# A change to a kernel

A Trainium2 kernel in Tile for eight cores. Each change is traced through the code before it is run; then its result is given, and at the end why.

## The inputs

From the reference program:

~~~python
kernel_name = 'mk_macaron_d1_jaxref_r8_261d13'
~~~

The reference program's inputs, by name, type and shape, before any split over the cores:

~~~text
L0_attn_resid: bfloat16 [4, 1024, 128]
L0_attn_W_Q: bfloat16 [128, 16, 64]
L0_attn_W_K: bfloat16 [128, 16, 64]
L0_attn_W_V: bfloat16 [128, 16, 64]
L0_attn_W_out: bfloat16 [64, 16, 128]
L0_attn_b_out: bfloat16 [128]
L0_ffn_wqkv: bfloat16 [2, 128, 1536]
L0_ffn_q_scale: bfloat16 [2, 64]
L0_ffn_k_scale: bfloat16 [2, 64]
L0_ffn_wo: bfloat16 [2, 512, 128]
L0_ffn_ln_g: bfloat16 [2, 128]
L0_ffn_ln_b: bfloat16 [2, 128]
L0_ffn_w1: bfloat16 [2, 128, 682]
L0_ffn_b1: bfloat16 [2, 682]
L0_ffn_w2: bfloat16 [2, 341, 128]
L0_ffn_b2: bfloat16 [2, 128]
~~~

## The kernel

This version passes the check below.

~~~python
import math
import numpy as np
import ml_dtypes
import concourse.bass as bass
import concourse.tile as tile
from concourse import mybir
from concourse.replica_groups import get_cc_xor_peer_info
from concourse.libnrt import (
    get_dma_mask_from_physical,
    logical_to_physical_core_id,
    CoreAddress,
)
BF = mybir.dt.bfloat16
F32 = mybir.dt.float32
AF = mybir.ActivationFunctionType
OP = mybir.AluOpType
ET = mybir.EngineType
T = 580
OFF = 444
HEADS = 8
CHUNKS = [(0, 324), (324, 256)]
TILES = [(0, 68, 0, 68)] + [(4 + 64 * (m - 1), 128, 4 + 64 * m, 64) for m in range(1, 9)]
BLOCKS = [(0, 68)] + [(68 + 128 * i, 128) for i in range(4)]
HT = [(0, 128), (128, 128), (256, 85)]
def input_shard_spec():
    return {}
def _tables():
    half = np.arange(0, 64, 2, dtype=np.float64)
    inv = 1.0 / 10000.0 ** (half / 64)
    t = np.arange(T, dtype=np.float64)
    fr = t[None, :] * inv[:, None]
    base = (half + 0.4 * 64) / (1.4 * 64)
    power = (t - 288) / 32.0
    sc = base[:, None] ** power[None, :]
    c, s = np.cos(fr), np.sin(fr)
    tab = np.stack([c * sc, s * sc, c / sc, s / sc], 0)
    tab = np.tile(tab[:, None], (1, 4, 1, 1)).reshape(4, 128, T)
    return np.ascontiguousarray(tab.transpose(1, 0, 2)).astype(np.float32)
class K:
    def __init__(self, tc, ins, outs):
        self.tc, self.nc, self.ins, self.outs = tc, tc.nc, ins, outs
def kernel(tc, ins, outs):
    nc = tc.nc
    A = lambda n: ins[n]
    resid = A("L0_attn_resid")
    out = outs[0]
    from contextlib import ExitStack
    with ExitStack() as st:
        cp = st.enter_context(tc.tile_pool(name="const", bufs=1))
        wk = st.enter_context(tc.tile_pool(name="work", bufs=2))
        ps = st.enter_context(tc.tile_pool(name="psum", bufs=1, space=bass.MemoryType.PSUM))
        TSET = {AF.Ln: "natural_log_exp_and_others", AF.Exp: "natural_log_exp_and_others",
                AF.Gelu: "gelu_and_others"}
        tstate = {"set": None, "pre": None, "users": []}
        def nosync(inst, to, why):
            tc.add_manual_dep(
                inst.ins,
                to.ins.name,
                mybir.DependencyInfo(
                    mybir.DependencyClass.NoSync, mybir.DependencyReason.DATA
                ),
                reason=why,
            )
        def actf(dst, src, func, **kw):
            ts = TSET.get(func)
            if ts is not None and ts != tstate["set"]:
                pre = nc.scalar.preload_act_table_set(ts)
                for u in tstate["users"]:
                    nosync(pre, u, "activation table order")
                if tstate["pre"] is not None:
                    nosync(pre, tstate["pre"], "activation table order")
                tstate.update(set=ts, pre=pre, users=[])
            i = nc.scalar.activation(dst, src, func, **kw)
            if ts is not None:
                nosync(i, tstate["pre"], "activation table order")
                tstate["users"].append(i)
            return i
        pid = nc.partition_id()
        hf = nc.snap(pid % 2)
        roff = nc.snap((pid // 2) * 1024 + hf * OFF)
        coff = nc.snap(hf * OFF)
        def const_np(eng, arr, name):
            d = nc.inline_tensor(arr.astype(ml_dtypes.bfloat16), name=name)
            t = cp.tile(list(arr.shape), BF, name=name + "_sb")
            eng.dma_start(out=t[:], in_=d[tuple(slice(None) for _ in arr.shape)])
            return t
        eye = np.eye(128)
        p = np.arange(128)
        blk = (p[:, None] // 32 == p[None, :] // 32).astype(np.float64)
        c64 = np.arange(64)
        band = ((c64[None, :] <= p[:, None]) & (p[:, None] <= 64 + c64[None, :])).astype(np.float64)
        band = (band - 1.0) * 1e30
        c68 = np.arange(68)
        band0 = np.zeros((128, 68))
        band0[:68] = (p[:68, None] <= c68[None, :]) & (c68[None, :] - p[:68, None] <= 64)
        band0 = (band0 - 1.0) * 1e30
        tri = (p[:, None] <= p[None, :]).astype(np.float64)
        mkl = np.zeros((128, 4, 128))
        mkr = np.zeros((128, 4, 132))
        for rr in range(4):
            for h in range(4):
                for k in range(32):
                    mkl[32 * h + k, rr, 32 * rr + k] = 1.0
                    mkr[32 * h + k, rr, 0:64] = band[32 * rr + k]
                    mkr[32 * h + k, rr, 64:132] = band0[32 * rr + k]
        allc = np.concatenate(
            [eye, eye - 1.0 / 128, np.full((128, 128), 1.0 / 128), blk, tri,
             mkl.reshape(128, 512), mkr.reshape(128, 528)], 1
        )
        xt = cp.tile([128, 5, 128], BF, name="xt")
        rf = resid[:, :, :].rearrange("b s d -> (b s) d")
        nc.sync.dma_start(
            out=xt[:, 1:5, :],
            in_=rf[bass.ds(roff + 68, 512), :].rearrange("(b p) d -> p b d", p=128),
        )
        cc_ = const_np(nc.scalar, allc, "consts")
        nc.sync.dma_start(out=xt[0:68, 0, :], in_=rf[bass.ds(roff, 68), :])
        wqkv = cp.tile([128, 2, 1536], BF, name="wqkv")
        nc.scalar.dma_start(out=wqkv[:, 0, :], in_=A("L0_ffn_wqkv")[0, :, :])
        vec = cp.tile([128, 128], BF, name="vec")
        nc.vector.memset(vec[:], 0.0)
        nc.sync.dma_start(
            out=vec[0:4, 0:32], in_=A("L0_ffn_q_scale")[:, :].rearrange("l (h d) -> (l h) d", h=2)
        )
        nc.sync.dma_start(
            out=vec[4:8, 0:32], in_=A("L0_ffn_k_scale")[:, :].rearrange("l (h d) -> (l h) d", h=2)
        )
        tabd = nc.inline_tensor(_tables().astype(ml_dtypes.bfloat16), name="rotary_tables")
        tabs = cp.tile([128, 4, T], BF, name="tabs")
        nc.scalar.dma_start(out=tabs[:], in_=tabd[:, :, :])
        nc.sync.dma_start(out=vec[8:10, :], in_=A("L0_ffn_ln_g")[:, :])
        nc.sync.dma_start(out=vec[10:12, :], in_=A("L0_ffn_ln_b")[:, :])
        nc.sync.dma_start(out=vec[12:14, :], in_=A("L0_ffn_b2")[:, :])
        nc.sync.dma_start(out=vec[14:15, :], in_=A("L0_attn_b_out")[:].unsqueeze(0))
        b1v = A("L0_ffn_b1")[:, :].rearrange("l (p n) -> (l p) n", p=2)
        for r4 in range(4):
            nc.sync.dma_start(
                out=vec[16 + 2 * r4 : 18 + 2 * r4, :],
                in_=b1v[r4, 0:256].rearrange("(i j) -> i j", i=2),
            )
        nc.sync.dma_start(out=vec[24:28, 0:85], in_=b1v[:, 256:341])
        w1 = cp.tile([128, 2, 682], BF, name="w1")
        nc.scalar.dma_start(out=w1[:], in_=A("L0_ffn_w1")[:, :, :].rearrange("l d n -> d l n"))
        wo = cp.tile([128, 2, 4, 128], BF, name="wo")
        nc.scalar.dma_start(
            out=wo[:], in_=A("L0_ffn_wo")[:, :, :].rearrange("l (c p) n -> p l c n", p=128)
        )
        w2 = cp.tile([128, 2, 3, 128], BF, name="w2")
        for l in range(2):
            nc.sync.dma_start(
                out=w2[:, l, 0:2, :],
                in_=A("L0_ffn_w2")[l, 0:256, :].rearrange("(c p) n -> p c n", p=128),
            )
        nc.sync.dma_start(
            out=w2[0:85, :, 2, :], in_=A("L0_ffn_w2")[:, 256:341, :].rearrange("l p n -> p l n")
        )
        nc.sync.dma_start(out=wqkv[:, 1, :], in_=A("L0_ffn_wqkv")[1, :, :])
        wat = cp.tile([128, 3, 512], BF, name="wat")
        hoff = nc.snap(hf * 512)
        for i, nm in enumerate(("L0_attn_W_Q", "L0_attn_W_K", "L0_attn_W_V")):
            nc.sync.dma_start(
                out=wat[:, i, :],
                in_=A(nm)[:, :, :].rearrange("d h k -> d (h k)")[:, bass.ds(hoff, 512)],
            )
        wout = cp.tile([128, 4, 128], BF, name="wout")
        h8 = nc.snap(hf * 8)
        for j in range(2):
            nc.sync.dma_start(
                out=wout[64 * j : 64 * j + 64, :, :],
                in_=A("L0_attn_W_out")[:, bass.ds(h8, 8), :].rearrange(
                    "c (p j) d -> j c p d", j=2
                )[j],
            )
        IDN = cc_[:, 0:128]
        CEN = cc_[:, 128:256]
        ONE = cc_[:, 256:384]
        BLK = cc_[:, 384:512]
        TRI = cc_[:, 512:640]
        MKL = cc_[:, 640:1152].rearrange("p (r c) -> p r c", r=4)
        MKR = cc_[:, 1152:1680].rearrange("p (r c) -> p r c", r=4)
        fc = cp.tile([128, 2], F32, name="fc")
        nc.vector.memset(fc[:, 0:1], 1e-5)
        nc.vector.memset(fc[:, 1:2], 0.5 * 17 * math.log(2.0))
        IHALF = cp.tile([128, 128], BF, name="ihalf")
        nc.vector.tensor_scalar_mul(IHALF[:], IDN, 0.5)
        def one(tag, name="ps"):
            return ps.tile([128, 512], F32, name=name, tag=tag, bufs=2)
        def sc2(name="sc"):
            return ps.tile([128, 2, 512], F32, name=name, tag="sc", bufs=2)
        nc.vector.tensor_copy(
            vec[0:8, 32:128].rearrange("p (r d) -> p r d", r=3),
            vec[0:8, 0:32].unsqueeze(1).to_broadcast([8, 3, 32]),
        )
        vtb = one("mm")[:].bitcast(BF)
        nc.tensor.transpose(vtb[:, 0:128], vec[:], IDN)
        col = cp.tile([128, 32], F32, name="col")
        nc.vector.tensor_copy(col[:], vtb[:, 0:32])
        lbb = cp.tile([128, 2], BF, name="lbb")
        nc.vector.tensor_copy(lbb[:], vtb[:, 10:12])
        LG = lambda l: col[:, 8 + l : 9 + l]
        B2 = lambda l: col[:, 12 + l : 13 + l]
        BOUT = col[:, 14:15]
        def B1C(l, part, i):
            r = 24 + 2 * l + part if i == 2 else 16 + (l * 2 + part) * 2 + i
            return col[0 : HT[i][1], r : r + 1]
        wqk = cp.tile([128, 2, 2, 2, 2, 4, 32], BF, name="wqk")
        for l in range(2):
            for qk in range(2):
                for half in range(2):
                    src = wqkv[:, l, qk * 512 : qk * 512 + 512].rearrange(
                        "p (g h f d) -> p g h f d", g=2, h=4, f=2
                    )[:, :, :, half, :]
                    e = nc.vector if l == 0 else nc.gpsimd
                    e.tensor_copy(wqk[:, l, qk, :, half, :, :], src)
        w1f = cp.tile([128, 2, 682], BF, name="w1f")
        b1c = cp.tile([128, 2, 6], F32, name="b1c")
        w2h = cp.tile([128, 3, 128], BF, name="w2h")
        b2h = cp.tile([128, 1], F32, name="b2h")
        for l in range(2):
            nc.vector.tensor_scalar_mul(w1f[:, l, :], w1[:, l, :], LG(l))
            pb = one("mm")
            for part in range(2):
                for i, (o, n) in enumerate(HT):
                    c = part * 3 + i
                    nc.tensor.matmul(
                        pb[0:n, c : c + 1],
                        lhsT=w1[:, l, part * 341 + o : part * 341 + o + n],
                        rhs=lbb[:, l : l + 1],
                        start=True,
                        stop=True,
                    )
            for part in range(2):
                for i, (o, n) in enumerate(HT):
                    c = part * 3 + i
                    nc.vector.tensor_tensor(
                        b1c[0:n, l, c : c + 1],
                        pb[0:n, c : c + 1],
                        B1C(l, part, i),
                        OP.add,
                    )
        nc.vector.tensor_scalar_mul(w2h[:, 0:2, :], w2[:, 1, 0:2, :], 0.5)
        nc.vector.tensor_scalar_mul(w2h[0:85, 2, :], w2[0:85, 1, 2, :], 0.5)
        nc.vector.tensor_scalar_mul(b2h[:], B2(1), 0.5)
        tb = cp.tile([128, 2, 2, 2, 2, T], BF, name="tb")
        for l in range(2):
            for qk in range(2):
                g = 8.0 if qk == 0 else 1.0
                for half in range(2):
                    cs = col[:, 4 * qk + 2 * l + half : 1 + 4 * qk + 2 * l + half]
                    co = col[:, 4 * qk + 2 * l + 1 - half : 2 + 4 * qk + 2 * l - half]
                    nc.vector.tensor_scalar(
                        tb[:, l, qk, 0, half, :], tabs[:, 2 * qk, :], cs, g, OP.mult, OP.mult
                    )
                    nc.vector.tensor_scalar(
                        tb[:, l, qk, 1, half, :],
                        tabs[:, 2 * qk + 1, :],
                        co,
                        -g if half == 0 else g,
                        OP.mult,
                        OP.mult,
                    )
        vb = [cp.tile([128, 10, 8, 65], BF, name=f"vb{i}") for i in range(2)]
        for v in vb:
            nc.gpsimd.memset(v[:, :, :, 64:65], 1.0)
        NREC = 32
        recs = cp.tile([128, NREC, 8], F32, name="recs")
        nc.gpsimd.memset(recs[:], 1.0)
        recn = [0]
        def ln_T(src, dst, n):
            pt = one("mm")
            nc.tensor.matmul(pt[:, :n], lhsT=CEN, rhs=src, start=True, stop=True)
            sq = wk.tile([128, 512], BF, name="lnsq")
            actf(sq[:, :n], pt[:, :n], AF.Square)
            pv = one("mm")
            nc.tensor.matmul(pv[:, :n], lhsT=ONE, rhs=sq[:, :n], start=True, stop=True)
            rs = wk.tile([128, 512], F32, name="lnlv")
            actf(rs[:, :n], pv[:, :n], AF.Ln, bias=fc[:, 0:1])
            actf(rs[:, :n], rs[:, :n], AF.Exp, scale=-0.5)
            nc.vector.tensor_tensor(dst, pt[:, :n], rs[:, :n], OP.mult)
        def skew(S, X, c0, n):
            nc.vector.tensor_copy(S[0:64, c0 : c0 + n], X[0:64, c0 : c0 + n])
            nc.vector.tensor_copy(S[64:128, c0 + 1 : c0 + 1 + n], X[64:128, c0 : c0 + n])
        def newS(name):
            S = wk.tile([128, T + 2], BF, name=name, bufs=2)
            nc.gpsimd.memset(S[64:128, 0:1], 0.0)
            return S
        def qkv_chunk(l, S, ci, rot):
            v = vb[l]
            c0, n = CHUNKS[ci]
            cs = slice(c0, c0 + n)
            raw = wk.tile([128, 2, 2, 2, 324], BF, name="raw", tag="raw", bufs=2)
            sq = wk.tile([128, 2, 2, 2, 324], BF, name="sq", tag="sq", bufs=1)
            for qk in range(2):
                lnb = wk.tile([128, 2, 324], F32, name="lnb", bufs=2)
                rn = wk.tile([128, 2, 324], BF, name="rn", bufs=2)
                for g in range(2):
                    for half in range(2):
                        pt = one("qa")
                        nc.tensor.matmul(
                            pt[:, :n],
                            lhsT=wqk[:, l, qk, g, half, :, :].rearrange("p h d -> p (h d)"),
                            rhs=S[:, cs],
                            start=True,
                            stop=True,
                        )
                        actf(sq[:, qk, g, half, :n], pt[:, :n], AF.Square)
                        actf(raw[:, qk, g, half, :n], pt[:, :n], AF.Copy)
                for g in range(2):
                    pt = one("qa")
                    for half in range(2):
                        nc.tensor.matmul(
                            pt[:, :n],
                            lhsT=BLK,
                            rhs=sq[:, qk, g, half, :n],
                            start=half == 0,
                            stop=half == 1,
                        )
                    actf(lnb[:, g, :n], pt[:, :n], AF.Ln, scale=float(2**17))
                actf(rn[:, :, :n], lnb[:, :, :n], AF.Exp, scale=-0.5, bias=fc[:, 1:2])
                nc.vector.tensor_scalar_min(rn[:, :, :n], rn[:, :, :n], 1e12)
                for g in range(2):
                    R = rot[:, qk, g, :, cs]
                    uu = wk.tile([128, 2, 324], BF, name="u", bufs=4)
                    nc.vector.tensor_tensor(
                        uu[:, :, :n], raw[:, qk, g, ::-1, :n], tb[:, l, qk, 1, :, cs], OP.mult
                    )
                    nc.vector.tensor_tensor(
                        R, raw[:, qk, g, :, :n], tb[:, l, qk, 0, :, cs], OP.mult
                    )
                    nc.gpsimd.tensor_tensor(R, R, uu[:, :, :n], OP.add)
                    nc.vector.tensor_tensor(
                        R,
                        R,
                        rn[:, g, :n].unsqueeze(1).to_broadcast([128, 2, n]),
                        OP.mult,
                    )
            for m in (0, 2, 4) if ci == 0 else (6, 8):
                k0, nk, q0, nq = TILES[m]
                pt = one("qa")
                nc.tensor.matmul(
                    pt[0:nk, :],
                    lhsT=S[:, k0 : k0 + nk],
                    rhs=wqkv[:, l, 1024:1536],
                    start=True,
                    stop=True,
                )
                src = pt[0:nk, :].rearrange("p (h d) -> p h d", h=8)
                if m in (2, 6):
                    actf(v[0:nk, m, :, 0:64], src, AF.Copy)
                else:
                    nc.vector.tensor_copy(v[0:nk, m, :, 0:64], src)
            if ci == 0:
                nc.sync.dma_start(out=v[0:64, 1], in_=v[4:68, 0])
                nc.sync.dma_start(out=v[64:128, 1:5:2], in_=v[0:64, 2:6:2])
                nc.sync.dma_start(out=v[0:64, 3], in_=v[64:128, 2])
            else:
                nc.sync.dma_start(out=v[0:64, 5:9:2], in_=v[64:128, 4:8:2])
                nc.sync.dma_start(out=v[64:128, 5:9:2], in_=v[0:64, 6:10:2])
        def win_chunk(l, X, ci, rot, X2, S2):
            v = vb[l]
            c0, n = CHUNKS[ci]
            cs = slice(c0, c0 + n)
            tl = [m for m in range(9) if c0 <= TILES[m][2] < c0 + n]
            w0 = 68 if ci == 0 else 0
            pbs = []
            for g in range(2):
                scs = [sc2("sc") for _ in range(2)]
                for rr in range(4):
                    for h in range(4):
                        nc.tensor.matmul(
                            scs[h // 2][:, h % 2, w0 : w0 + 256].rearrange("p (w c) -> p w c", c=64),
                            lhsT=MKL[32 * h : 32 * h + 32, rr, :],
                            rhs=MKR[32 * h : 32 * h + 32, rr, 0:64]
                            .unsqueeze(1)
                            .to_broadcast([32, 4, 64]),
                            start=rr == 0,
                            stop=False,
                            skip_group_check=True,
                            tile_position=(32 * h, 0),
                        )
                if ci == 0:
                    for rr in range(3):
                        for h in range(4):
                            nc.tensor.matmul(
                                scs[h // 2][0:68, h % 2, 0:68],
                                lhsT=MKL[32 * h : 32 * h + 32, rr, 0:68],
                                rhs=MKR[32 * h : 32 * h + 32, rr, 64:132],
                                start=False,
                                stop=False,
                                skip_group_check=True,
                                tile_position=(32 * h, 0),
                            )
                for m in tl:
                    k0, nk, q0, nq = TILES[m]
                    o = q0 - c0
                    for half in range(2):
                        for h in range(4):
                            nc.tensor.matmul(
                                scs[h // 2][0:nk, h % 2, o : o + nq],
                                lhsT=rot[32 * h : 32 * h + 32, 1, g, half, k0 : k0 + nk],
                                rhs=rot[32 * h : 32 * h + 32, 0, g, half, q0 : q0 + nq],
                                start=False,
                                stop=half == 1,
                                skip_group_check=True,
                                tile_position=(32 * h, 0),
                            )
                pb = wk.tile([128, 4, 324], BF, name="pb", tag="pb", bufs=4)
                for x in range(2):
                    if ci == 0:
                        actf(pb[0:68, 2 * x : 2 * x + 2, 0:68], scs[x][0:68, :, 0:68], AF.Exp)
                    actf(
                        pb[:, 2 * x : 2 * x + 2, w0 : w0 + 256], scs[x][:, :, w0 : w0 + 256], AF.Exp
                    )
                pbs.append(pb)
            zT = wk.tile([128, 4, 324], BF, name="zT", bufs=2)
            bl = [b for b in BLOCKS if c0 <= b[0] < c0 + n]
            zs = []
            for b0, nb in bl:
                z = sc2("z")
                zs.append(z)
                ml = [m for m in tl if b0 <= TILES[m][2] < b0 + nb]
                for h in range(8):
                    for m in ml:
                        k0, nk, q0, nq = TILES[m]
                        nc.tensor.matmul(
                            z[q0 - b0 : q0 - b0 + nq, h // 4, (h % 4) * 65 : (h % 4) * 65 + 65],
                            lhsT=pbs[h // 4][0:nk, h % 4, q0 - c0 : q0 - c0 + nq],
                            rhs=v[0:nk, m, h, :],
                            start=True,
                            stop=True,
                        )
            for (b0, nb), z in zip(bl, zs):
                zv = z[0:nb, :, 0:260].rearrange("p g (h d) -> p g h d", h=4)
                rc = recs[0:nb, recn[0], :].rearrange("p (g h) -> p g h", g=2)
                recn[0] += 1
                nc.vector.reciprocal(rc, zv[:, :, :, 64])
                zn = wk.tile([128, 512], BF, name="zn", bufs=3)
                for g in range(2):
                    nc.vector.tensor_tensor(
                        zn[0:nb, g * 256 : g * 256 + 256].rearrange("p (h d) -> p h d", h=4),
                        zv[:, g, :, 0:64],
                        rc[:, g, :].unsqueeze(2).to_broadcast([nb, 4, 64]),
                        OP.mult,
                    )
                tp = sc2("tp")[:, 0, :]
                tpb = tp.bitcast(BF)
                for j in range(4):
                    nc.tensor.transpose(
                        tpb[:, j * 128 : j * 128 + nb],
                        zn[0:nb, j * 128 : j * 128 + 128],
                        cc_[0:nb, 0:nb],
                    )
                nc.vector.tensor_copy(
                    zT[:, :, b0 - c0 : b0 - c0 + nb],
                    tpb[:, 0:512].rearrange("p (j c) -> p j c", j=4)[:, :, 0:nb],
                )
            po = sc2("po")[:, 0, :]
            for j in range(4):
                nc.tensor.matmul(
                    po[:, :n], lhsT=wo[:, l, j, :], rhs=zT[:, j, :n], start=j == 0, stop=j == 3
                )
            nc.vector.tensor_tensor(X2[:, cs], po[:, :n], X[:, cs], OP.add)
            skew(S2, X2, c0, n)
        def glu_chunk(l, hn, ci):
            c0, n = CHUNKS[ci]
            ga = wk.tile([128, 3, 324], BF, name="ga", bufs=2)
            for i, (o, m) in enumerate(HT):
                pts = [one("mm") for _ in range(2)]
                for part in (1, 0):
                    nc.tensor.matmul(
                        pts[part][0:m, :n],
                        lhsT=w1f[:, l, part * 341 + o : part * 341 + o + m],
                        rhs=hn[:, :n],
                        start=True,
                        stop=True,
                    )
                gl = wk.tile([128, 324], BF, name="gl", bufs=3)
                actf(gl[0:m, :n], pts[1][0:m, :n], AF.Gelu, bias=b1c[0:m, l, 3 + i : 4 + i])
                nc.vector.scalar_tensor_tensor(
                    ga[0:m, i, :n],
                    pts[0][0:m, :n],
                    b1c[0:m, l, i : i + 1],
                    gl[0:m, :n],
                    OP.add,
                    OP.mult,
                )
            return ga
        def ffn(xT, final):
            X = wk.tile([128, T], BF, name="X0", tag="X0", bufs=2)
            S = newS("S0")
            rots = [
                wk.tile([128, 2, 2, 2, T], BF, name="rot", tag="rot", bufs=2) for _ in range(2)
            ]
            res = cp.tile([128, 5, 128] if final else [128, T], BF, name="y" if final else "x1")
            if final:
                nc.gpsimd.memset(res[:, 0, :], 0.0)
            def lnin(ci):
                c0, n = CHUNKS[ci]
                ln_T(xT[:, c0 : c0 + n], X[:, c0 : c0 + n], n)
                skew(S, X, c0, n)
            def lnmid(S2, ci):
                c0, n = CHUNKS[ci]
                hn = wk.tile([128, 324], BF, name="hn", bufs=2)
                ln_T(S2[:, c0 : c0 + n], hn[:, :n], n)
                return hn
            def out0(ga, ci, X2, X3, S3):
                c0, n = CHUNKS[ci]
                po = one("mm", "po")
                for i, (o, m) in enumerate(HT):
                    nc.tensor.matmul(
                        po[:, :n], lhsT=w2[0:m, 0, i, :], rhs=ga[0:m, i, :n], start=i == 0, stop=i == 2
                    )
                nc.vector.scalar_tensor_tensor(
                    X3[:, c0 : c0 + n], po[:, :n], B2(0), X2[:, c0 : c0 + n], OP.add, OP.add
                )
                skew(S3, X3, c0, n)
            def out1(ga, ci, X2):
                c0, n = CHUNKS[ci]
                if not final:
                    po = one("mm", "po")
                    for i, (o, m) in enumerate(HT):
                        nc.tensor.matmul(
                            po[:, :n], lhsT=w2h[0:m, i, :], rhs=ga[0:m, i, :n], start=i == 0, stop=False
                        )
                    nc.tensor.matmul(
                        po[:, :n], lhsT=IHALF[:], rhs=X2[:, c0 : c0 + n], start=False, stop=True
                    )
                    nc.vector.scalar_tensor_tensor(
                        res[:, c0 : c0 + n], po[:, :n], b2h[:], xT[:, c0 : c0 + n], OP.add, OP.add
                    )
                    return
                def tok(po, p0, np_, sl):
                    gs = slice(sl.start - c0, sl.stop - c0, sl.step)
                    for i, (o, m) in enumerate(HT):
                        nc.tensor.matmul(
                            po, lhsT=ga[0:m, i, gs], rhs=w2h[0:m, i, :], start=i == 0, stop=False
                        )
                    nc.tensor.matmul(po, lhsT=X2[:, sl], rhs=IHALF[:], start=False, stop=False)
                    nc.tensor.matmul(po, lhsT=xT[:, sl], rhs=IDN, start=False, stop=True)
                if ci == 0:
                    po = one("mm", "po")
                    tok(po[0:68, 0:128], 0, 68, slice(0, 68, 1))
                    nc.vector.tensor_tensor(res[0:68, 0, :], po[0:68, 0:128], b2row[0:68, :], OP.add)
                p0 = 64 * ci
                po = one("mm", "po")
                for k in range(4):
                    b0 = 68 + 256 * ci + k
                    tok(po[p0 : p0 + 64, k * 128 : k * 128 + 128], p0, 64, slice(b0, b0 + 253, 4))
                nc.vector.tensor_tensor(
                    res[p0 : p0 + 64, 1:5, :],
                    po[p0 : p0 + 64, :].rearrange("p (k d) -> p k d", k=4),
                    b2row[p0 : p0 + 64, :].unsqueeze(1).to_broadcast([64, 4, 128]),
                    OP.add,
                )
            lnin(0)
            qkv_chunk(0, S, 0, rots[0])
            lnin(1)
            for l in range(2):
                X2 = wk.tile([128, T], BF, name="X2", tag="X2", bufs=2)
                S2 = newS("S2")
                if l == 0:
                    X3 = wk.tile([128, T], BF, name="X3", bufs=1)
                    S3 = newS("S3")
                win_chunk(l, X, 0, rots[l], X2, S2)
                hn = lnmid(S2, 0)
                qkv_chunk(l, S, 1, rots[l])
                ga = glu_chunk(l, hn, 0)
                if l == 0:
                    out0(ga, 0, X2, X3, S3)
                else:
                    out1(ga, 0, X2)
                win_chunk(l, X, 1, rots[l], X2, S2)
                hn = lnmid(S2, 1)
                if l == 0:
                    qkv_chunk(1, S3, 0, rots[1])
                ga = glu_chunk(l, hn, 1)
                if l == 0:
                    out0(ga, 1, X2, X3, S3)
                    X, S = X3, S3
                else:
                    out1(ga, 1, X2)
            return res
        b2row = cp.tile([128, 128], F32, name="b2row")
        b2m = cp.tile([128, 128], BF, name="b2m")
        nc.vector.tensor_copy(b2m[:], B2(1).to_broadcast([128, 128]))
        pt = one("mm")
        nc.tensor.matmul(pt[:, 0:128], lhsT=b2m[:], rhs=IHALF[:], start=True, stop=True)
        nc.vector.tensor_copy(b2row[:], pt[:, 0:128])
        xT = cp.tile([128, T], BF, name="xT")
        tp = one("mm", "tp")
        tpb = tp.bitcast(BF)
        for bi, (b0, nb) in enumerate(BLOCKS):
            nc.tensor.transpose(tpb[:, b0 : b0 + nb], xt[0:nb, bi, :], cc_[0:nb, 0:nb])
        nc.vector.tensor_copy(xT[:], tpb[:, 0:T])
        xg = cp.tile([128, 1024], BF, name="xg")
        pr = cp.tile([128, T], BF, name="pr")
        yg = cp.tile([128, 8, 5, 128], BF, name="yg")
        nc.gpsimd.memset(yg[:], 0.0)
        grp = [list(range(8))]
        cc = st.enter_context(
            tc.collective(replica_groups=grp, shared_outs=[xg[:], pr[:], yg[:]], sems=3)
        )
        x1 = ffn(xT, False)
        if True:
            for arm in tc.SwitchCoreId([ET.Pool], n=512):
                r = arm.logical % 8
                pi = get_cc_xor_peer_info(arm.logical, 1, node_id_4=arm.node_id_4)
                if r % 2 == 0:
                    src, dst = x1[:, 0:576], xg[:, 0:576]
                else:
                    src, dst = x1[:, 132:580], xg[:, 576:1024]
                cc.remote_dma(
                    dst,
                    src,
                    remote_sem=cc.sems[0],
                    pid=pi.peer_pid,
                    routing_id=pi.peer_routing_id,
                    dma_engine_mask=pi.peer_dma_mask,
                )
                nc.gpsimd.tensor_copy(dst, src)
                inc = bin(pi.peer_dma_mask).count("1")
            cc.wait_inc(cc.sems[0], inc, acquire=[xg[:]])
        xn = cp.tile([128, 1024], BF, name="xn")
        for c in range(0, 1024, 512):
            ln_T(xg[:, c : c + 512], xn[:, c : c + 512], 512)
        QT = wk.tile([128, 4, 1024], BF, name="QT", tag="rot", bufs=2)
        KT = wk.tile([128, 4, 1024], BF, name="KT", tag="rot", bufs=2)
        va = wk.tile([128, 8, 8, 65], BF, name="va", tag="sq", bufs=1)
        nc.gpsimd.memset(va[:, :, :, 64:65], 1.0)
        for j in range(4):
            for i, dstt in ((0, QT), (1, KT)):
                pt = sc2()
                for c in range(2):
                    nc.tensor.matmul(
                        pt[:, c, :],
                        lhsT=wat[:, i, j * 128 : j * 128 + 128],
                        rhs=xn[:, c * 512 : c * 512 + 512],
                        start=True,
                        stop=True,
                    )
                nc.vector.tensor_copy(
                    dstt[:, j, :].rearrange("p (c n) -> p c n", c=2), pt[:]
                )
        for k in range(4):
            pt = sc2()
            for c in range(2):
                kk = 2 * k + c
                nc.tensor.matmul(
                    pt[:, c, :],
                    lhsT=xn[:, kk * 128 : kk * 128 + 128],
                    rhs=wat[:, 2, :],
                    start=True,
                    stop=True,
                )
            nc.vector.tensor_copy(
                va[:, 2 * k : 2 * k + 2, :, 0:64],
                pt[:].rearrange("p c (h d) -> p c h d", h=8),
            )
        pp = cp.tile([128, 1024], BF, name="pp")
        for qc in range(2):
            znt = wk.tile([128, 4, 512], BF, name="znt", tag="raw", bufs=2)
            znq = [znt[:, i, :] for i in range(4)]
            for j in range(4):
                z = [one("mm" if j % 2 == 0 else "qa", "zc") for _ in range(2)]
                nk = 4 * qc + 4
                for kt in range(nk):
                    q0 = max(kt * 128, qc * 512)
                    n = qc * 512 + 512 - q0
                    o = q0 - qc * 512
                    sct = ps.tile([128, 2, 512], F32, name="scc", tag="sc", bufs=2)
                    for hh in range(2):
                        nc.tensor.matmul(
                            sct[:, hh, :n],
                            lhsT=KT[64 * hh : 64 * hh + 64, j, kt * 128 : kt * 128 + 128],
                            rhs=QT[64 * hh : 64 * hh + 64, j, q0 : q0 + n],
                            start=True,
                            stop=True,
                        )
                    pe = wk.tile([128, 2, 512], BF, name="pe", tag="pb", bufs=4)
                    actf(pe[:, :, :n], sct[:, :, :n], AF.Exp, scale=0.125)
                    if kt >= 4 * qc:
                        nc.vector.tensor_tensor(
                            pe[:, :, 0:128],
                            pe[:, :, 0:128],
                            TRI.unsqueeze(1).to_broadcast([128, 2, 128]),
                            OP.mult,
                        )
                    for hh in range(2):
                        for qt in range(o // 128, 4):
                            nc.tensor.matmul(
                                z[hh][:, qt * 65 : qt * 65 + 65],
                                lhsT=pe[:, hh, qt * 128 - o : qt * 128 - o + 128],
                                rhs=va[:, kt, 2 * j + hh, :],
                                start=(kt == 0 and qt == 0),
                                stop=(kt == 4 * qc + qt),
                                skip_group_check=True,
                            )
                rc = recs[:, recn[0], :].rearrange("p (g q) -> p g q", g=2)
                recn[0] += 1
                for hh in range(2):
                    zv = z[hh][:, 0:260].rearrange("p (q d) -> p q d", q=4)
                    nc.vector.reciprocal(rc[:, hh, :], zv[:, :, 64])
                    nc.vector.tensor_tensor(
                        znt[:, :, j * 128 + hh * 64 : j * 128 + hh * 64 + 64],
                        zv[:, :, 0:64],
                        rc[:, hh, :].unsqueeze(2).to_broadcast([128, 4, 64]),
                        OP.mult,
                    )
            zT = wk.tile([128, 4, 512], BF, name="zTa", tag="raw", bufs=2)
            for qt in range(4):
                tp = one("mm", "tp")
                tpb = tp.bitcast(BF)
                for j in range(4):
                    nc.tensor.transpose(
                        tpb[:, j * 128 : j * 128 + 128], znq[qt][:, j * 128 : j * 128 + 128], IDN
                    )
                nc.vector.tensor_copy(
                    zT[:, :, qt * 128 : qt * 128 + 128],
                    tpb[:, 0:512].rearrange("p (j c) -> p j c", j=4),
                )
            po = one("mm", "po")
            for j in range(4):
                nc.tensor.matmul(
                    po[:, :], lhsT=wout[:, j, :], rhs=zT[:, j, :], start=j == 0, stop=j == 3
                )
            nc.vector.tensor_copy(pp[:, qc * 512 : qc * 512 + 512], po[:, :])
        if True:
            for arm in tc.SwitchCoreId([ET.Pool], n=512):
                r = arm.logical % 8
                pi = get_cc_xor_peer_info(arm.logical, 1, node_id_4=arm.node_id_4)
                src = pp[:, OFF : OFF + T] if r % 2 == 0 else pp[:, 0:T]
                cc.remote_dma(
                    pr[:],
                    src,
                    remote_sem=cc.sems[1],
                    pid=pi.peer_pid,
                    routing_id=pi.peer_routing_id,
                    dma_engine_mask=pi.peer_dma_mask,
                )
                inc = bin(pi.peer_dma_mask).count("1")
            cc.wait_inc(cc.sems[1], inc, acquire=[pr[:]])
        own = cp.tile([128, T], F32, name="own")
        nc.vector.scalar_tensor_tensor(
            own[:], xg[:, bass.ds(coff, T)], BOUT, pp[:, bass.ds(coff, T)], OP.add, OP.add
        )
        x2T = cp.tile([128, T], BF, name="x2T")
        nc.vector.tensor_tensor(x2T[:], own[:], pr[:], OP.add)
        y = ffn(x2T, True)
        if True:
            for arm in tc.SwitchCoreId([ET.Pool], n=512):
                r = arm.logical % 8
                if r == 0:
                    nc.gpsimd.tensor_copy(yg[:, 0, :, :], y[:])
                    total = 0
                    me = logical_to_physical_core_id(arm.logical, arm.node_id_4)
                    for o in range(1, 8):
                        pc = logical_to_physical_core_id(arm.logical + o, arm.node_id_4)
                        total += bin(get_dma_mask_from_physical(pc, me)).count("1")
                    cc.wait_inc(cc.sems[2], total, acquire=[yg[:]])
                else:
                    me = logical_to_physical_core_id(arm.logical, arm.node_id_4)
                    z0 = logical_to_physical_core_id(arm.logical - r, arm.node_id_4)
                    ca = CoreAddress.from_physical(z0)
                    cc.remote_dma(
                        yg[:, r, :, :],
                        y[:],
                        remote_sem=cc.sems[2],
                        pid=ca.pnc,
                        routing_id=ca.rid,
                        dma_engine_mask=get_dma_mask_from_physical(me, z0),
                    )
        nc.scalar.dma_start(
            out=out[:, 0:68, :].rearrange("b p d -> p b d"), in_=yg[0:68, 0:8:2, 0, :]
        )
        nc.sync.dma_start(
            out=out[:, 68:576, :].rearrange("b (p k) d -> p b (k d)", k=4),
            in_=yg[0:127, 0:8:2, 1:5, :].rearrange("p b k d -> p b (k d)"),
        )
        nc.scalar.dma_start(
            out=out[:, 576:1024, :].rearrange("b (p k) d -> p b (k d)", k=4),
            in_=yg[16:128, 1:8:2, 1:5, :].rearrange("p b k d -> p b (k d)"),
        )
~~~

## The check

Each version is built for the chip and then run in the instruction-level simulator with its race detector on. The run must end, and the outputs must be finite and agree with the reference within bounds. A version can fail by a data race, a semaphore race, a deadlock, NaN or inf, wrong values, a read of memory that it has not written, or a refusal by the build. The simulator fills memory that was never written with NaN and refuses most reads of bytes that still belong to an earlier tile. Tile gives a tile its slot at its first write; tiles of one tag take their slots in the order in which the code first writes them, while other ready work may be reordered; a deadlock over slots is found when the kernel is built. The race detector takes semaphore waits and drains, with what follows from them, as order. Queue order serves between TensorE's matmuls and transposes, except in the row-tile case below; on another engine it does not order a compute instruction's write after an earlier compute instruction's read, whatever the distance. It also counts as data races, when nothing orders them, two engines on one PSUM bank and 32-partition quadrant, reads included; two matmuls from different row tiles of one tiling mode into one bank and quadrant; and two Pool instructions in which different Q7 cores both read or both write the same 16 partitions, the cores being counted from each operand's start partition. A wait on an engine's compute instruction covers its earlier compute instructions. Most reads of SBUF or PSUM bytes last written under another tensor's name are refused, padding included.

## Change 1, to the kernel above

~~~diff
--- before.py
+++ after.py
@@ -103,48 +103,48 @@
                     mkl[32 * h + k, rr, 32 * rr + k] = 1.0
                     mkr[32 * h + k, rr, 0:64] = band[32 * rr + k]
                     mkr[32 * h + k, rr, 64:132] = band0[32 * rr + k]
-        allc = np.concatenate(
-            [eye, eye - 1.0 / 128, np.full((128, 128), 1.0 / 128), blk, tri,
-             mkl.reshape(128, 512), mkr.reshape(128, 528)], 1
-        )
+        ca = np.concatenate([eye, eye - 1.0 / 128, np.full((128, 128), 1.0 / 128), blk], 1)
+        cb = np.concatenate([tri, mkl.reshape(128, 512), mkr.reshape(128, 528)], 1)
+        sqk = cp.tile([8, 128], BF, name="sqk")
+        nc.sync.dma_start(
+            out=sqk[0:4, 0:32], in_=A("L0_ffn_q_scale")[:, :].rearrange("l (h d) -> (l h) d", h=2)
+        )
+        nc.sync.dma_start(
+            out=sqk[4:8, 0:32], in_=A("L0_ffn_k_scale")[:, :].rearrange("l (h d) -> (l h) d", h=2)
+        )
+        cc_ = const_np(nc.scalar, ca, "consts")
+        wqkv = cp.tile([128, 2, 1536], BF, name="wqkv")
+        nc.scalar.dma_start(out=wqkv[:, 0, :], in_=A("L0_ffn_wqkv")[0, :, :])
         xt = cp.tile([128, 5, 128], BF, name="xt")
         rf = resid[:, :, :].rearrange("b s d -> (b s) d")
         nc.sync.dma_start(
             out=xt[:, 1:5, :],
             in_=rf[bass.ds(roff + 68, 512), :].rearrange("(b p) d -> p b d", p=128),
         )
-        cc_ = const_np(nc.scalar, allc, "consts")
         nc.sync.dma_start(out=xt[0:68, 0, :], in_=rf[bass.ds(roff, 68), :])
-        wqkv = cp.tile([128, 2, 1536], BF, name="wqkv")
-        nc.scalar.dma_start(out=wqkv[:, 0, :], in_=A("L0_ffn_wqkv")[0, :, :])
-        vec = cp.tile([128, 128], BF, name="vec")
-        nc.vector.memset(vec[:], 0.0)
-        nc.sync.dma_start(
-            out=vec[0:4, 0:32], in_=A("L0_ffn_q_scale")[:, :].rearrange("l (h d) -> (l h) d", h=2)
-        )
-        nc.sync.dma_start(
-            out=vec[4:8, 0:32], in_=A("L0_ffn_k_scale")[:, :].rearrange("l (h d) -> (l h) d", h=2)
-        )
         tabd = nc.inline_tensor(_tables().astype(ml_dtypes.bfloat16), name="rotary_tables")
         tabs = cp.tile([128, 4, T], BF, name="tabs")
         nc.scalar.dma_start(out=tabs[:], in_=tabd[:, :, :])
-        nc.sync.dma_start(out=vec[8:10, :], in_=A("L0_ffn_ln_g")[:, :])
-        nc.sync.dma_start(out=vec[10:12, :], in_=A("L0_ffn_ln_b")[:, :])
-        nc.sync.dma_start(out=vec[12:14, :], in_=A("L0_ffn_b2")[:, :])
-        nc.sync.dma_start(out=vec[14:15, :], in_=A("L0_attn_b_out")[:].unsqueeze(0))
+        cb_ = const_np(nc.scalar, cb, "masks")
+        vec = cp.tile([128, 128], BF, name="vec")
+        nc.vector.memset(vec[:], 0.0)
+        w1 = cp.tile([128, 2, 682], BF, name="w1")
+        nc.sync.dma_start(out=w1[:], in_=A("L0_ffn_w1")[:, :, :].rearrange("l d n -> d l n"))
+        wo = cp.tile([128, 2, 4, 128], BF, name="wo")
+        nc.sync.dma_start(
+            out=wo[:], in_=A("L0_ffn_wo")[:, :, :].rearrange("l (c p) n -> p l c n", p=128)
+        )
+        nc.sync.dma_start(out=vec[0:2, :], in_=A("L0_ffn_ln_g")[:, :])
+        nc.sync.dma_start(out=vec[2:4, :], in_=A("L0_ffn_ln_b")[:, :])
+        nc.sync.dma_start(out=vec[4:6, :], in_=A("L0_ffn_b2")[:, :])
+        nc.sync.dma_start(out=vec[6:7, :], in_=A("L0_attn_b_out")[:].unsqueeze(0))
         b1v = A("L0_ffn_b1")[:, :].rearrange("l (p n) -> (l p) n", p=2)
         for r4 in range(4):
             nc.sync.dma_start(
-                out=vec[16 + 2 * r4 : 18 + 2 * r4, :],
+                out=vec[8 + 2 * r4 : 10 + 2 * r4, :],
                 in_=b1v[r4, 0:256].rearrange("(i j) -> i j", i=2),
             )
-        nc.sync.dma_start(out=vec[24:28, 0:85], in_=b1v[:, 256:341])
-        w1 = cp.tile([128, 2, 682], BF, name="w1")
-        nc.scalar.dma_start(out=w1[:], in_=A("L0_ffn_w1")[:, :, :].rearrange("l d n -> d l n"))
-        wo = cp.tile([128, 2, 4, 128], BF, name="wo")
-        nc.scalar.dma_start(
-            out=wo[:], in_=A("L0_ffn_wo")[:, :, :].rearrange("l (c p) n -> p l c n", p=128)
-        )
+        nc.sync.dma_start(out=vec[16:20, 0:85], in_=b1v[:, 256:341])
         w2 = cp.tile([128, 2, 3, 128], BF, name="w2")
         for l in range(2):
             nc.sync.dma_start(
@@ -175,36 +175,28 @@
         CEN = cc_[:, 128:256]
         ONE = cc_[:, 256:384]
         BLK = cc_[:, 384:512]
-        TRI = cc_[:, 512:640]
-        MKL = cc_[:, 640:1152].rearrange("p (r c) -> p r c", r=4)
-        MKR = cc_[:, 1152:1680].rearrange("p (r c) -> p r c", r=4)
+        TRI = cb_[:, 0:128]
+        MKL = cb_[:, 128:640].rearrange("p (r c) -> p r c", r=4)
+        MKR = cb_[:, 640:1168].rearrange("p (r c) -> p r c", r=4)
         fc = cp.tile([128, 2], F32, name="fc")
         nc.vector.memset(fc[:, 0:1], 1e-5)
         nc.vector.memset(fc[:, 1:2], 0.5 * 17 * math.log(2.0))
         IHALF = cp.tile([128, 128], BF, name="ihalf")
-        nc.vector.tensor_scalar_mul(IHALF[:], IDN, 0.5)
         def one(tag, name="ps"):
             return ps.tile([128, 512], F32, name=name, tag=tag, bufs=2)
         def sc2(name="sc"):
             return ps.tile([128, 2, 512], F32, name=name, tag="sc", bufs=2)
         nc.vector.tensor_copy(
-            vec[0:8, 32:128].rearrange("p (r d) -> p r d", r=3),
-            vec[0:8, 0:32].unsqueeze(1).to_broadcast([8, 3, 32]),
-        )
-        vtb = one("mm")[:].bitcast(BF)
-        nc.tensor.transpose(vtb[:, 0:128], vec[:], IDN)
-        col = cp.tile([128, 32], F32, name="col")
-        nc.vector.tensor_copy(col[:], vtb[:, 0:32])
-        lbb = cp.tile([128, 2], BF, name="lbb")
-        nc.vector.tensor_copy(lbb[:], vtb[:, 10:12])
-        LG = lambda l: col[:, 8 + l : 9 + l]
-        B2 = lambda l: col[:, 12 + l : 13 + l]
-        BOUT = col[:, 14:15]
-        def B1C(l, part, i):
-            r = 24 + 2 * l + part if i == 2 else 16 + (l * 2 + part) * 2 + i
-            return col[0 : HT[i][1], r : r + 1]
+            sqk[:, 32:128].rearrange("p (r d) -> p r d", r=3),
+            sqk[:, 0:32].unsqueeze(1).to_broadcast([8, 3, 32]),
+        )
+        svt = one("mm")[:].bitcast(BF)
+        nc.tensor.transpose(svt[:, 0:8], sqk[:], cc_[0:8, 0:8])
+        scol = cp.tile([128, 8], F32, name="scol")
+        nc.vector.tensor_copy(scol[:], svt[:, 0:8])
         wqk = cp.tile([128, 2, 2, 2, 2, 4, 32], BF, name="wqk")
-        for l in range(2):
+        tb = cp.tile([128, 2, 2, 2, 2, T], BF, name="tb")
+        def layer_tables(l):
             for qk in range(2):
                 for half in range(2):
                     src = wqkv[:, l, qk * 512 : qk * 512 + 512].rearrange(
@@ -212,53 +204,77 @@
                     )[:, :, :, half, :]
                     e = nc.vector if l == 0 else nc.gpsimd
                     e.tensor_copy(wqk[:, l, qk, :, half, :, :], src)
+            for qk in range(2):
+                g = 8.0 if qk == 0 else 1.0
+                for half in range(2):
+                    c = 4 * qk + 2 * l + half
+                    o = 4 * qk + 2 * l + 1 - half
+                    nc.vector.tensor_scalar(
+                        tb[:, l, qk, 0, half, :],
+                        tabs[:, 2 * qk, :],
+                        scol[:, c : c + 1],
+                        g,
+                        OP.mult,
+                        OP.mult,
+                    )
+                    nc.vector.tensor_scalar(
+                        tb[:, l, qk, 1, half, :],
+                        tabs[:, 2 * qk + 1, :],
+                        scol[:, o : o + 1],
+                        -g if half == 0 else g,
+                        OP.mult,
+                        OP.mult,
+                    )
+        col = cp.tile([128, 32], F32, name="col")
+        lbb = cp.tile([128, 2], BF, name="lbb")
+        LG = lambda l: col[:, l : l + 1]
+        B2 = lambda l: col[:, 4 + l : 5 + l]
+        BOUT = col[:, 6:7]
+        def B1C(l, part, i):
+            r = 16 + 2 * l + part if i == 2 else 8 + (l * 2 + part) * 2 + i
+            return col[0 : HT[i][1], r : r + 1]
         w1f = cp.tile([128, 2, 682], BF, name="w1f")
         b1c = cp.tile([128, 2, 6], F32, name="b1c")
         w2h = cp.tile([128, 3, 128], BF, name="w2h")
         b2h = cp.tile([128, 1], F32, name="b2h")
-        for l in range(2):
-            nc.vector.tensor_scalar_mul(w1f[:, l, :], w1[:, l, :], LG(l))
-            pb = one("mm")
-            for part in range(2):
-                for i, (o, n) in enumerate(HT):
-                    c = part * 3 + i
-                    nc.tensor.matmul(
-                        pb[0:n, c : c + 1],
-                        lhsT=w1[:, l, part * 341 + o : part * 341 + o + n],
-                        rhs=lbb[:, l : l + 1],
-                        start=True,
-                        stop=True,
-                    )
-            for part in range(2):
-                for i, (o, n) in enumerate(HT):
-                    c = part * 3 + i
-                    nc.vector.tensor_tensor(
-                        b1c[0:n, l, c : c + 1],
-                        pb[0:n, c : c + 1],
-                        B1C(l, part, i),
-                        OP.add,
-                    )
-        nc.vector.tensor_scalar_mul(w2h[:, 0:2, :], w2[:, 1, 0:2, :], 0.5)
-        nc.vector.tensor_scalar_mul(w2h[0:85, 2, :], w2[0:85, 1, 2, :], 0.5)
-        nc.vector.tensor_scalar_mul(b2h[:], B2(1), 0.5)
-        tb = cp.tile([128, 2, 2, 2, 2, T], BF, name="tb")
-        for l in range(2):
-            for qk in range(2):
-                g = 8.0 if qk == 0 else 1.0
-                for half in range(2):
-                    cs = col[:, 4 * qk + 2 * l + half : 1 + 4 * qk + 2 * l + half]
-                    co = col[:, 4 * qk + 2 * l + 1 - half : 2 + 4 * qk + 2 * l - half]
-                    nc.vector.tensor_scalar(
-                        tb[:, l, qk, 0, half, :], tabs[:, 2 * qk, :], cs, g, OP.mult, OP.mult
-                    )
-                    nc.vector.tensor_scalar(
-                        tb[:, l, qk, 1, half, :],
-                        tabs[:, 2 * qk + 1, :],
-                        co,
-                        -g if half == 0 else g,
-                        OP.mult,
-                        OP.mult,
-                    )
+        b2row = cp.tile([128, 128], F32, name="b2row")
+        b2m = cp.tile([128, 128], BF, name="b2m")
+        def late_setup():
+            vtb = one("mm")[:].bitcast(BF)
+            nc.tensor.transpose(vtb[:, 0:128], vec[:], IDN)
+            nc.vector.tensor_copy(col[:], vtb[:, 0:32])
+            nc.vector.tensor_copy(lbb[:], vtb[:, 2:4])
+            nc.vector.tensor_scalar_mul(IHALF[:], IDN, 0.5)
+            for l in range(2):
+                nc.vector.tensor_scalar_mul(w1f[:, l, :], w1[:, l, :], LG(l))
+                pb = one("mm")
+                for part in range(2):
+                    for i, (o, n) in enumerate(HT):
+                        c = part * 3 + i
+                        nc.tensor.matmul(
+                            pb[0:n, c : c + 1],
+                            lhsT=w1[:, l, part * 341 + o : part * 341 + o + n],
+                            rhs=lbb[:, l : l + 1],
+                            start=True,
+                            stop=True,
+                        )
+                for part in range(2):
+                    for i, (o, n) in enumerate(HT):
+                        c = part * 3 + i
+                        nc.vector.tensor_tensor(
+                            b1c[0:n, l, c : c + 1],
+                            pb[0:n, c : c + 1],
+                            B1C(l, part, i),
+                            OP.add,
+                        )
+            nc.vector.tensor_scalar_mul(w2h[:, 0:2, :], w2[:, 1, 0:2, :], 0.5)
+            nc.vector.tensor_scalar_mul(w2h[0:85, 2, :], w2[0:85, 1, 2, :], 0.5)
+            nc.vector.tensor_scalar_mul(b2h[:], B2(1), 0.5)
+            nc.vector.tensor_copy(b2m[:], B2(1).to_broadcast([128, 128]))
+            pt = one("mm")
+            nc.tensor.matmul(pt[:, 0:128], lhsT=b2m[:], rhs=IHALF[:], start=True, stop=True)
+            nc.vector.tensor_copy(b2row[:], pt[:, 0:128])
+            layer_tables(1)
         vb = [cp.tile([128, 10, 8, 65], BF, name=f"vb{i}") for i in range(2)]
         for v in vb:
             nc.gpsimd.memset(v[:, :, :, 64:65], 1.0)
@@ -303,8 +319,13 @@
                             start=True,
                             stop=True,
                         )
-                        actf(sq[:, qk, g, half, :n], pt[:, :n], AF.Square)
+                        if g == 0:
+                            actf(sq[:, qk, g, half, :n], pt[:, :n], AF.Square)
                         actf(raw[:, qk, g, half, :n], pt[:, :n], AF.Copy)
+                    if g == 1:
+                        nc.gpsimd.tensor_tensor(
+                            sq[:, qk, g, :, :n], raw[:, qk, g, :, :n], raw[:, qk, g, :, :n], OP.mult
+                        )
                 for g in range(2):
                     pt = one("qa")
                     for half in range(2):
@@ -485,7 +506,7 @@
                     OP.mult,
                 )
             return ga
-        def ffn(xT, final):
+        def ffn(xT, final, hook=None):
             X = wk.tile([128, T], BF, name="X0", tag="X0", bufs=2)
             S = newS("S0")
             rots = [
@@ -555,6 +576,8 @@
             lnin(0)
             qkv_chunk(0, S, 0, rots[0])
             lnin(1)
+            if hook is not None:
+                hook()
             for l in range(2):
                 X2 = wk.tile([128, T], BF, name="X2", tag="X2", bufs=2)
                 S2 = newS("S2")
@@ -580,12 +603,7 @@
                 else:
                     out1(ga, 1, X2)
             return res
-        b2row = cp.tile([128, 128], F32, name="b2row")
-        b2m = cp.tile([128, 128], BF, name="b2m")
-        nc.vector.tensor_copy(b2m[:], B2(1).to_broadcast([128, 128]))
-        pt = one("mm")
-        nc.tensor.matmul(pt[:, 0:128], lhsT=b2m[:], rhs=IHALF[:], start=True, stop=True)
-        nc.vector.tensor_copy(b2row[:], pt[:, 0:128])
+        layer_tables(0)
         xT = cp.tile([128, T], BF, name="xT")
         tp = one("mm", "tp")
         tpb = tp.bitcast(BF)
@@ -595,12 +613,11 @@
         xg = cp.tile([128, 1024], BF, name="xg")
         pr = cp.tile([128, T], BF, name="pr")
         yg = cp.tile([128, 8, 5, 128], BF, name="yg")
-        nc.gpsimd.memset(yg[:], 0.0)
         grp = [list(range(8))]
         cc = st.enter_context(
             tc.collective(replica_groups=grp, shared_outs=[xg[:], pr[:], yg[:]], sems=3)
         )
-        x1 = ffn(xT, False)
+        x1 = ffn(xT, False, late_setup)
         if True:
             for arm in tc.SwitchCoreId([ET.Pool], n=512):
                 r = arm.logical % 8
~~~

### Trace

1. Hunks in order.
 (a) `allc` becomes `ca` (512 columns) and `cb` (1168). A new `sqk` [8,128] takes the q and k scales. The DMAs are reordered, and `vec` rows move down by 8.
 (b) `TRI`, `MKL`, `MKR` index `cb_`. The `svt` transpose uses tag "mm", and `scol` is new.
 (c) `layer_tables(l)` gathers the `wqk` copies and the `tb` products; `late_setup()` gathers `col`, `lbb`, `IHALF`, `w1f`, `b1c`, `w2h`, `b2h`, `b2m`, `b2row` and `layer_tables(1)`.
 (d) `sq` for g == 1 is squared on Pool from `raw`.
 (e) `ffn` gains `hook`, called after `lnin(1)`.
 (f) `layer_tables(0)` runs before `xT`; `nc.gpsimd.memset(yg[:], 0.0)` is deleted.

2. Constant columns. `ca` holds eye 0–127, CEN 128–255, ONE 256–383, BLK 384–511, and those slices are unchanged. `cb` holds tri 0–127, then mkl 512 columns to 639, then mkr 528 columns to 1167. `MKR = cb_[:, 640:1168]` matches 4 × 132 = 528. Indices agree.

3. Does any `vec` column go astray? ln_g is in rows 0–1 and `LG(l)` is column l. ln_b is in rows 2–3 and `lbb` copies `vtb[:, 2:4]`. b2 is in rows 4–5 and `B2` is 4+l. b_out is row 6, as in `BOUT`. For b1, r4 = 0 gives rows 8–9 and r4 = 3 gives 14–15; `B1C(1,1,1)` gives 8 + 3·2 + 1 = 15. The tails sit in rows 16–19, and `B1C(1,1,2)` gives 16+2+1 = 19. Row 7 and the unused rows come from the memset. The mapping is consistent.

4. `sqk`: rows 0–3 are q and 4–7 are k, each row l·2+half. The DVE copy fills columns 32–127 from 0–31, so all 8×128 elements are written before the transpose. The transpose takes [8,128] with identity `cc_[0:8, 0:8]` into [128,8], an even count of 2-byte elements, so the Trainium skill's PSUM page, which has 2-byte transposes writing in pairs, gives every element its address. `scol` column 4·qk+2·l+half runs from 0 to 7 (qk=1, l=1, half=1). Partner column o for half=0 is c+1, for half=1 is c−1, as before.

5. Is anything read before the hook writes it? In the first `ffn`, `lnin(0)` reads `CEN`, `ONE`, `fc`. `qkv_chunk(0, ...)` reads `wqk[:, 0]` and `tb[:, 0]`, written by `layer_tables(0)`, plus `BLK` and `wqkv[:, 0]`. `lnin(1)` adds nothing. The hook then writes `w1f`, `b1c`, `IHALF`, `w2h` and layer 1. Readers `glu_chunk`, `out0`, `out1` and `qkv_chunk(1, ...)` all come later. Inside the hook, `IHALF` is written before the `b2m` matmul. `b2row` is read in the second `ffn`, and `BOUT` only at `own`. Closed by the position of `hook()` before `for l in range(2)`.

6. Slots of "mm" (bufs 2). Order is now `svt`, `tp`, then the LN pairs, then `vtb`, `pb`, `pb`, `pt`. Each hook tile is evacuated by DVE before the one two later needs its slot: `vtb` by two copies, each `pb` by six adds (`b1c[0:n, l, c : c + 1]`), `pt` by the `b2row` copy. In `ln_T`, `pt` and `pv` hold two slots until the final multiply, which needs neither a third slot nor the hook. No cycle arises. The removed `b2row` block had the same single tile.

7. The Pool square: is it legal and ordered? `raw[:, qk, 1, :, :n]` and `sq[:, qk, 1, :, :n]` are both SBUF bf16, starting at partition 0, so core k touches partitions 16k on in every operand; the GPSIMD page allows elementwise work there. Neighbouring Pool adds `R, R, uu` also start at 0. The `S[64:128, 0:1]` memsets touch other bytes. ACT writes `raw`, Pool reads it, and TensorE reads `sq` in the BLK matmul; Tile generates those waits. `sq` has one buffer, so the chunk 1 write waits for the chunk 0 matmuls. The later tenants `va` (tag sq) and `znt` (tag raw) wait on all accessors, the Pool reads included. Squaring a bf16-rounded value costs well under a percent in a norm. No failure.

8. PSUM "qa" bank: for g == 1 only the ACT Copy reads `pt` now, one reader fewer. The Pool never touches PSUM. No new pair of engines there.

9. The deleted memset. Who writes `yg` on each core? In the last switch, r == 0 runs `nc.gpsimd.tensor_copy(yg[:, 0, :, :], y[:])` and waits for seven arrivals. Every r ≠ 0 runs `cc.remote_dma(yg[:, r, :, :], y[:], ...)` with `z0`, the physical core of `arm.logical - r`, as destination. So those bytes land in core 0's SBUF, not in the sender's.

10. Core 0: `y[:, 0, :]` is memset whole and then rows 0–67 are written. `y[:, 1:5, :]` is written on 0–63 by ci = 0 and on 64–127 by ci = 1. With slots 0–7 all written, its output reads are covered.

11. Core 1, as a middle case core 4, and core 7: local `yg` receives no local copy and no remote write, since all seven senders aim at r = 0. After the switch, outside any arm, every core runs `in_=yg[0:68, 0:8:2, 0, :]`, `in_=yg[0:127, 0:8:2, 1:5, :]` and `in_=yg[16:128, 1:8:2, 1:5, :]`. Formerly these returned the zeros of the memset. Does another line fill them? `tc.collective(... shared_outs=[xg[:], pr[:], yg[:]] ...)` only names the buffer, and `xg` and `pr`, also without a memset, are wholly or sufficiently written by the exchanges before being read. Nothing closes this for `yg`.

12. Placement of those bytes: `yg` is the only tile of its tag in "const", the pool opened first, so no earlier tile owned the slot; it holds NaN fill. The three DMAs on seven cores read never-written memory and put NaN in `out`. One doubt remains: the passing version wrote zeros there, so those cores' values are evidently not compared with the full result. Whether their finiteness or the read itself is examined is not in the printed lines, though the check names both.

13. Remaining: SBUF growth is `sqk` and `scol`, a few hundred bytes. Activation table order is untouched, since `TSET` tracks neither Square nor Copy.

14. Weighing. Index shifts, slots and the Pool square hold. The one fault is certain on every schedule: cores 1–7 read a `yg` that nobody writes there. The unwritten read precedes the NaN output it causes. The forecast is a failure by reading unwritten memory, tempered by the chance that only core 0's output is judged.

Verdict before the run: it reads memory that it has not written, or goes out of bounds (chance of passing: 36 in 100).

### Result

The version read memory that it had not written, or went out of bounds.

~~~text
concourse.bass_interp.WorkerFailure: Worker process crashed during simulation: 2 (exit code 1), 3 (exit code 1), 4 (exit code 1), 5 (exit code 1), 6 (exit code 1), 7 (exit code 1), 8 (exit code 1)
Worker 2 raised RuntimeError: Attempt to read data for sbuf tensor yg_308 (id: 37) accessed memory that's uninitialized
(The other workers' errors are in this exception's `raised`, and on stderr.)
~~~

## Trying a fix

Steps 9 to 12 already found this fault. Workers 2 to 8 are the seven senders, and worker 2's line names `yg_308` (id 37), the local `yg` their final output DMAs read. The zero fill before `tc.collective` must return, ahead of any remote arrival.

~~~diff
--- before.py
+++ after.py
@@ -614,4 +614,5 @@
         pr = cp.tile([128, T], BF, name="pr")
         yg = cp.tile([128, 8, 5, 128], BF, name="yg")
+        nc.gpsimd.memset(yg[:], 0.0)
         grp = [list(range(8))]
         cc = st.enter_context(
~~~

The memset writes all 128 partitions and 8 slots of `yg` on every core, so all three output DMAs read written bytes. Its place before `tc.collective` is the one that passed. It adds no tile, semaphore or space. The risk left is a second fault, such as a wrong value on core 0 or a race with the new Pool square, which the early stop could have hidden; steps 2 to 8 recount cleanly. Chance of passing: 90 in 100.

The patched version passed the check.

The pass confirms that the restored `nc.gpsimd.memset(yg[:], 0.0)` cures the unwritten read in the simulator; the patched version was not run on a chip. It gives up one part of the change, the removal of that fill from the Pool queue, and keeps the rest. The forecast's "steps 2 to 8 recount cleanly" is false: step 6 has `pv` held until the final multiply, though the Ln activation reads it last, and step 7's ground "touch other bytes" does not answer the check's rule.

## Why change 1 failed

The rule that decides the case is the check's own: a DMA's read of SBUF bytes that the program has not written is refused, whether or not the value matters. Before the change, the fill of `yg` on every core protected the three output DMAs, which stand outside every arm.

On a chip the DMAs would run and those seven cores would store leftover SBUF contents in `out`; the first core's slots are all written. Whether the other cores' outputs matter is not printed, so harm is unclear.

The trace in hindsight. The forecast was right. Steps 9 to 12 decided it: deleted memset, seven senders all aimed at core 0, output reads outside every arm. Step 7 clears the `S[64:128, 0:1]` memsets on a false ground, that they "touch other bytes": the check goes by Q7 core and 16 partitions, and a memset that starts at partition 64 puts core 0 on partitions 64 to 79, where the new Pool square has core 4. Step 7 names no order for those pairs. The patched version keeps these memsets on Pool and passed, so the check reported no race there; the pass does not make the ground true. Step 6 slips in a detail that does not change its conclusion: in `ln_T`, `pv` is last read by the Ln activation, so only `pt` is held until the final multiply. Step 12's NaN in `out` did not come about, since the read itself was refused. Its doubt whether "the read itself" is examined is settled by the failing run: it is. Its remark that those cores' values are "evidently not compared with the full result" agrees with the patched version, whose zeros in those cores' `yg` were accepted. Step 14 left room for a pass on that doubt, and the verdict put it at 36 in 100, though the stated check already names the read of unwritten memory as a failure.

To carry over. When a change drops a memset of a buffer filled by a gather to one core, list which bytes of it each core writes locally or receives, and compare that with the bytes that the same core later reads; reads outside the arms run on every core.
